# Gated cross-attention and gated feed-forward block with layer norms

A Trainium2 kernel in raw Bass, and a series of changes to it. Each change is traced through the code, then its result is given.

The kernel lays its work out as two lists of steps, a narrow one in split low precision and a wide one in fp32 that is there for inputs the narrow one does not cover. Each engine walks the same list and executes the step kinds that belong to it: PE transposes and multiplies into PSUM banks, DVE and ACT empty the banks, Pool does part of the norms and splits, and SP moves data and stores rows. The `Plan` object numbers the steps of each kind and assigns PSUM banks, so that a wait can name the count a step must reach. Counting semaphores such as `pool_done`, `var_ready`, `rstd_ready`, `normed1` and `work_filled` order the engines, and `dve_done` orders DVE against itself.

## The inputs

The reference program's inputs, by name, type and shape:

~~~text
x: float32 [4, 512, 256]
ctx_2048: float32 [4, 512, 512]
mask_BxS2_ik0: int32 [4, 512]
g_xattn: float32 [1]
g_ffn: float32 [1]
L0_xattn_b: float32 [1]
L0_ffn_w_gate: int32 [768, 256]
L0_ffn_w_up: int32 [768, 256]
L0_ffn_w_down: int32 [256, 768]
~~~

## The kernel

This version passes the check below. Parts that the changes do not touch are left out, as marked.

~~~python
from contextlib import ExitStack
import concourse.bass as bass
from concourse import mybir
F32 = mybir.dt.float32
F16 = mybir.dt.float16
BF16 = mybir.dt.bfloat16
I32 = mybir.dt.int32
ALU = mybir.AluOpType
ACT = mybir.ActivationFunctionType
AX = mybir.AxisListType
P = 128
NH, DH = 8, 32
HG = P // DH
NG = NH // HG
NPART = 3
Q_BY_DMA = 4
N_BY_DMA = (1, 2, 3, 4)
LN_EPS = 1e-5
MASK_STEP = -1e30
W_SCALE = 1.0 / 127.0
W_LIMIT = 2047.0
H_SHRINK = 1.0 / 8.0
SQUARES = 512
WARM_UP = (8, 2, 4, 4, 9, 3)
K_LIMIT = 7500.0
SHUT_OUT = -42496.0
WIDE = "wide_"
class Plan:
    def __init__(self, steps, n_early, early_banks, banks, emptied_by):
        self.emptied_by = emptied_by
        self.nth, self.of_kind, self.fill, self.who, self.rank = {}, {}, {}, [], []
        self.banks, self.before, last = [], [], {}
        for place, step in enumerate(steps):
            kind = step[0].removeprefix(WIDE)
            assert step not in self.nth, step
            self.nth[step] = len(self.of_kind.setdefault(kind, []))
            self.of_kind[kind].append(step)
            engine = emptied_by_engine(kind, step)
            if engine is not None:
                n = self.fill[step] = len(self.who)
                choice = early_banks if place < n_early else banks
                bank = choice[n % len(choice)]
                self.banks.append(bank)
                self.before.append(last.get(bank))
                last[bank] = n
                self.who.append(engine)
                self.rank.append(self.who.count(engine))
    def bank(self, step):
        return self.banks[self.fill[step]]
    def filled(self, step):
        return self.fill[step] + 1
    def emptied(self, step):
        n = self.fill[step]
        return self.emptied_by[self.who[n]], self.rank[n]
    def last_user(self, step):
        n = self.before[self.fill[step]]
        return None if n is None else (self.emptied_by[self.who[n]], self.rank[n])
    def early_users(self, bank):
        mine = [n for n, b in enumerate(self.banks) if b == bank]
        return [(self.emptied_by[who], max(self.rank[n] for n in mine if self.who[n] == who))
                for who in self.emptied_by if any(self.who[n] == who for n in mine)]
def emptied_by_engine(kind, step):
    if kind in ("mask_t", "k_stack", "flag_sum", "row_max", "attn_t", "k_block"):
        return "dve"
    if kind in ("mask_rows", "max_t", "q_wide", "n_t"):
        return "act"
    if kind == "q_stack":
        return "dve" if step[1:] == (1, 1) else "act"
    if kind == "w_t":
        return "dve"
    if kind == "w_wide":
        return "act" if step[1] % 2 else "dve"
    return None
def norm1_on_pool(step):
    return step[0] == "norm1" and step[1] in (2, 3)
def narrow_steps(B, MT, NC):
# ... lines 77 to 91 left out
    LAG = 4
    def put(*what, when=True):
        steps.extend(what if when else ())
    downs = [0]
    def unit(n, lag=LAG):
        put(("hidden", *units[n % len(units)]), when=0 <= n < len(units))
        put(("h_split", *units[(n - 1) % len(units)]), when=0 <= n - 1 < len(units))
        for d in range(downs[0], min(n - lag + 1, len(units))):
            put(("down", *units[d]))
            put(("finish", d // MT), when=d % MT == MT - 1)
        downs[0] = max(downs[0], n - lag + 1)
    def product(n):
        put(("product", *units[n % len(units)]), when=0 <= n < len(units))
# ... lines 105 to 111 left out
        def scores(i):
            put(("scores", b, half, i // 2, c, i % 2))
        def chore():
            put(*(chores.pop(0) if chores else ()))
# ... lines 116 to 192 left out
def wide_steps(B, MT, NC):
    R = 2 * B
    steps = [("mask_parts",)]
    for b in range(B):
        steps += [("load", b)] + [(part, *w, 2 * b + h) for h in range(2) for part, w in (("stats", (1,)), ("norm1", ()))]
        steps += [("q_wide", b, g) for g in range(NG)] + [("mask_rows", b)]
        steps += [("k_block", b, c, g) for c in range(NC) for g in range(NG)]
# ... lines 200 to 209 left out
    for r in range(R):
        steps += [("stats", 2, r), ("norm2", r), ("n_t", r)]
        steps += [(kind, r, m) for m in range(MT) for kind in ("hidden", "product")]
        steps += [("down", r, m) for m in range(MT)] + [("finish", r)]
    return [(WIDE + s[0], *s[1:]) for s in steps]
def flamingo_block_kernel(nc, x, ctx, mask, g_xattn, g_ffn, attn_b, w_gate, w_up, w_down, out):
    B, S, D = x.shape
    SK = ctx.shape[1]
    HID = w_gate.shape[0]
    QT, NC, MT, KD = S // P, SK // P, HID // P, D // P
    LAST = NC - 1
    NT, R, SH = B * QT, 2 * B, S // 2
    assert (NH * DH, ctx.shape[2], D, QT, NC) == (D, 2 * D, 256, 4, 4)
    Q_SCALE_SQ = 1.0 / DH
    stack = ExitStack()
    with stack:
        def sb(name, shape, dt):
            return stack.enter_context(nc.sbuf_tensor(name, shape, dt))
        def sem(name):
            return stack.enter_context(nc.semaphore(name))
        x_sb = sb("x_sb", [P, NT, D], F32)
        kv = sb("kv", [P, B, 2 * D], F32)
        kv_rest = sb("kv_rest", [P, LAST, 2 * D], F32)
        NLB = 4
        norm32 = sb("norm32", [P, NLB, 2, D], F32)
        norm16 = sb("norm16", [P, 2, 2, 2, D], F16)
        q_parts = sb("q_parts", [P, NLB, 2 * NH, 2, 2, DH], F16)
        k_parts = sb("k_parts", [P, 2, NH, 2, 2, DH], F16)
        q_stacks = sb("q_stacks", [P, B, NH, S], F16)
        k_stacks = sb("k_stacks", [P, B, NH, P], F16)
        NPB = 8
# ... lines 241 to 247 left out
        NHB = 4
# ... lines 249 to 252 left out
        attn = sb("attn", [P, 2, D], F32)
        ident32 = sb("ident32", [P, P], F32)
        ident16 = sb("ident16", [P, P], F16)
        identb = sb("identb", [P, P], BF16)
        ones32 = sb("ones32", [P, 1], F32)
        sum_cols = sb("sum_cols", [P, NG, DH], F32)
        head_rows = sb("head_rows", [P, NH], BF16)
        max_sel = sb("max_sel", [P, NH, P], BF16)
        ones_b = sb("ones_b", [P, P], BF16)
        neg_half = sb("neg_half", [P, 2], F32)
        gates = sb("gates", [P, 3], F32)
        tanh_g = sb("tanh_g", [P, 2], F32)
        y_scale = sb("y_scale", [P, 1], F32)
        stats = sb("stats", [P, 2, 6], F32)
        mv = sb("mv", [P, NLB, 2, 2], F32)
        var_eps = sb("var_eps", [P, NLB, 2], F32)
        rstd = sb("rstd", [P, NLB, 2], F32)
        mask_raw = sb("mask_raw", [B * NC, P], I32)
        mask_f = sb("mask_f", [B * NC, P], F32)
        mask_k = sb("mask_k", [P, B * NC], F32)
        key_bias = sb("key_bias", [P, B * NC], F32)
        rest = sb("rest", [P, B * NC], F32)
        bias_parts = sb("bias_parts", [P, B * NC, NPART], BF16)
        bias_rows = sb("bias_rows", [P, B * NC, P], BF16)
        NSUMS = 3 * MT * D // SQUARES + 1
        square_sums = sb("square_sums", [P, NSUMS], F32)
        dump = sb("dump", [P, B, D], F32)
        NZERO = B * NC + NSUMS
        checks = sb("checks", [P, NZERO + B], F32)
        verdict = sb("verdict", [1, 4], F32)
        wide_flag = sb("wide_flag", [1, 1], I32)
        max_c = sb("max_c", [P, QT, NH, NC], F32)
        neg_max = sb("neg_max", [P, QT, NH], F32)
        max_rest = sb("max_rest", [P, QT, NH], F32)
        max_cols = sb("max_cols", [P, QT, P], BF16)
        max_rows = sb("max_rows", [P, 2, SH], BF16)
        recip = sb("recip", [P, 2, NH], F32)
        mask_row = sb("mask_row", [1, B, P], I32)
        bias_row = sb("bias_row", [P, B, P], BF16)
        exp_bias = sb("exp_bias", [P, B], F32)
        max_cols16 = sb("max_cols16", [P, QT, P], F16)
        max_rows16 = max_rows[:, :, :].rearrange("p n s -> p (n s)").bitcast(F16).rearrange("p (n s) -> p n s", n=2)
        last_mask = mask_k[:, :].rearrange("p (b c) -> p b c", c=NC)[:, :, LAST]
        max_sel16 = kv_rest[:, 0, :].bitcast(F16).rearrange("p (h k) -> p h k", h=NH)
        max_parts = max_cols[:, :, 0:NPART * NH].rearrange("p t (a h) -> p t a h", a=NPART)
        q_mem = q_stacks[:, :, :, :].rearrange("p b h s -> p (b h s)").bitcast(F32)
        k_blocks = q_mem[:, 0:NC * NH * P].rearrange("p (c h k) -> p c h k", c=NC, h=NH)
        q_wide = q_mem[:, NC * NH * P:NC * NH * P + NG * S].rearrange("p (g s) -> p g s", g=NG)
# ... lines 301 to 307 left out
        ps = stack.enter_context(nc.psum_tensor("ps", [P, 8, 512], F32))
        WORK, SCORES, O_BANK, HID_BANKS, Y_BANK = (0, 1), (2, 3), 4, (5, 6), 7
        def bank32(n):
            return ps[:, n, :]
        def bank16(n):
            return ps[:, n, :].bitcast(F16)
        def bankb(n):
            return ps[:, n, :].bitcast(BF16)
        def sums_at(wide):
            return bank32(HID_BANKS[0])[:, 0:SH] if wide else bank32(O_BANK)[:, SH:2 * SH]
        x_loaded = [sem(f"x_loaded{r}") for r in range(R)]
        kv_loaded = [sem(f"kv_loaded{b}") for b in range(B)]
        kv_rest_loaded = sem("kv_rest_loaded")
        mask_row_loaded, bias_row_ready = sem("mask_row_loaded"), sem("bias_row_ready")
        mask_loaded, gates_loaded = sem("mask_loaded"), sem("gates_loaded")
        w_loaded = [sem(f"w_loaded{i}") for i in range(3)]
        pool_done = sem("pool_done")
        CONSTS = 13 + NPART
        selector_ready = sem("selector_ready")
        zeros_written = sem("zeros_written")
        tanh_ready = sem("tanh_ready")
        dve_done = sem("dve_done")
        mask_cast, bias_split = sem("mask_cast"), sem("bias_split")
        key_bias_ready, exp_bias_ready = sem("key_bias_ready"), sem("exp_bias_ready")
        checks_made, squares_summed = sem("checks_made"), sem("squares_summed")
        flag_ready = sem("flag_ready")
        k_high, k_low = sem("k_high"), sem("k_low")
        var_ready, rstd_ready = sem("var_ready"), sem("rstd_ready")
        var_eps_ready = sem("var_eps_ready")
        normed1, normed2 = sem("normed1"), sem("normed2")
        norm_high, norm_low, q_doubled = sem("norm_high"), sem("norm_low"), sem("q_doubled")
        w_cast, w_wide_cast = sem("w_cast"), sem("w_wide_cast")
        work_filled = sem("work_filled")
        emptied_by = {"dve": sem("work_emptied_dve"), "act": sem("work_emptied_act")}
        max_split = sem("max_split")
        scores_filled, exp_done = sem("scores_filled"), sem("exp_done")
        o_summed, weighed, o_copied = sem("o_summed"), sem("weighed"), sem("o_copied")
        q_turned = {r: sem(f"q_turned{r}") for r in range(Q_BY_DMA, R)}
# ... lines 346 to 354 left out
        plan = Plan(narrow + wide, n_early, WORK + HID_BANKS, WORK, emptied_by)
        def ln_slot(kind, which, r):
            pre = WIDE if kind.startswith(WIDE) else ""
            return plan.nth[pre + "stats", which, r] % NLB
        def norm_before(kind, which, r):
            pre = WIDE if kind.startswith(WIDE) else ""
            place = plan.nth[pre + "stats", which, r]
            return None if place < NLB else plan.of_kind["stats"][place - NLB]
        def wait_normed(eng, stats_step):
            kind, which, r = stats_step
            step = (kind.replace("stats", f"norm{which}"), r)
            if step in plan.nth:
                eng.wait_ge(normed1 if which == 1 else normed2, plan.nth[step] + 1)
        def wait_norm_used(eng, kind, which, r):
            before = norm_before(kind, which, r)
            if before is None:
                return
            k, w, p = before
            if not k.startswith(WIDE):
                if ("low", w, p) in plan.nth:
                    eng.wait_ge(norm_low, plan.nth["low", w, p] + 1)
            elif w == 1:
                if (WIDE + "q_wide", p // 2, NG - 1) in plan.nth:
                    eng.wait_ge(work_filled, plan.filled((WIDE + "q_wide", p // 2, NG - 1)))
            else:
                eng.wait_ge(work_filled, plan.filled((WIDE + "n_t", p)))
        def norm_parts(step):
            kind, which, r = step
            slot = ln_slot(kind, which, r)
            if which == 2:
                n = r % 2
                return norm32[:, slot, :, :], norm16[:, n, :, 0, :], norm16[:, n, :, 1, :]
            full = norm32[:, slot, :, :].rearrange("p t (h d) -> p (t h) d", h=NH)
            return full, q_parts[:, r % NLB, :, 0, 0, :], q_parts[:, r % NLB, :, 0, 1, :]
        def key_parts(b):
            full = kv[:, b, 0:D].rearrange("p (h d) -> p h d", h=NH).unsqueeze(2).to_broadcast((P, NH, 2, DH))
            return full, k_parts[:, b % 2, :, 0, :, :], k_parts[:, b % 2, :, 1, :, :]
        def mask_blocks(step, table):
            return table.rearrange("p (b c) k -> p b c k", c=NC)[:, step[1], :, :]
        def chunk_kv(b, c):
            return kv[:, b, :] if c == LAST else kv_rest[:, c, :]
        def q_stack_out(step):
            _, b, qt = step
            return (q_stacks[:, b, :, qt * P:(qt + 1) * P],
                    bank16(plan.bank(step)).rearrange("p (h k) -> p h k", h=NH))
        def weights_out(step):
            w, half = divmod(step[1], 2)
            got = bank16(plan.bank(step))[:, 0:MT * P].rearrange("p (m k) -> p m k", m=MT)
            if w < 2:
                return w_gu_t[:, w, half, :].rearrange("p (m k) -> p m k", m=MT), got
            return w_d_t[:, :, half * P:(half + 1) * P], got
        def wide_weights_out(step):
            wh, part = divmod(step[1], 2)
            w, half = divmod(wh, 2)
            M2 = MT // 2
            got = bank32(plan.bank(step))[:, 0:M2 * P].rearrange("p (m k) -> p m k", m=M2)
            if w < 2:
                return (w_gu_t32[:, w, half, part * M2 * P:(part + 1) * M2 * P]
                        .rearrange("p (m k) -> p m k", m=M2), got)
            return w_d_t32[:, part * M2:(part + 1) * M2, half * P:(half + 1) * P], got
        block = stack.enter_context(nc.Block())
        def load_x(eng, r):
            eng.dma_start(x_sb[:, 2 * r:2 * r + 2, :],
                          x[r // 2, (r % 2) * SH:(r % 2 + 1) * SH, :].rearrange("(t p) d -> p t d", p=P)
                          ).then_inc(x_loaded[r], 16)
        def load_kv(eng, b):
            eng.dma_start(kv[:, b, :], ctx[b, LAST * P:SK, :]).then_inc(kv_loaded[b], 16)
# ... lines 422 to 440 left out
            def store_rows(r, done):
                sp.dma_start(out[r // 2, (r % 2) * SH:(r % 2 + 1) * SH, :].rearrange("(t p) d -> p t d", p=P),
                             x_sb[:, 2 * r:2 * r + 2, :]).then_inc(done, 16)
            def run(steps):
                for step in steps:
                    kind = step[0].removeprefix(WIDE)
                    if kind == "n_turn":
                        r = step[1]
                        sp.wait_ge(norm_high, plan.nth["high", 2, r] + 1)
                        sp.wait_ge(norm_low, plan.nth["low", 2, r] + 1)
                        if r >= 2:
                            sp.wait_ge(hid_filled, (r - 1) * MT)
                        sp.dma_start_transpose(
                            n_t16[:, r % 2, :, :, :].rearrange("p t k s -> p (t k) s"),
                            norm16[:, r % 2, :, :, :].rearrange("p t l d -> p (t l d)")).then_inc(n_turned[r], 16)
                    elif kind == "q_turn":
                        r = step[1]
                        sp.wait_ge(q_doubled, r + 1)
                        for t in range(2):
                            qt = 2 * (r % 2) + t
                            sp.dma_start_transpose(
                                q_stacks[:, r // 2, :, qt * P:(qt + 1) * P],
                                q_parts[:, r % NLB, t * NH:(t + 1) * NH, :, :, :].rearrange("p h a l d -> p (h a l d)")
                            ).then_inc(q_turned[r], 16)
                    elif kind == "load":
                        b = step[1]
                        for r in (2 * b, 2 * b + 1):
                            load_x(sp, r)
                        if b >= 1:
                            used = plan.nth[WIDE + "weigh_d", b - 1, 1, NG - 1, NC - 1]
                            sp.wait_ge(weighed, used + 1)
                        sp.dma_start(kv_rest[:, :, :], ctx[b, 0:LAST * P, :].rearrange("(c p) d -> p c d", p=P)
                                     ).then_inc(kv_rest_loaded, 16)
                    elif kind == "finish":
                        r = step[1]
                        sp.wait_ge(y_read, plan.nth[step] + 1)
                        store_rows(r, stored)
# ... lines 478 to 484 left out
                sp.wait_ge(stored, 16 * (R - 1))
                run(wide[:-1])
                sp.wait_ge(stored, 32 * (R - 1))
            sp.wait_ge(last_finished, 1)
            store_rows(R - 1, last_stored)
            sp.wait_ge(last_stored, 16)
            sp.wait_ge(stored, 16 * (R - 1))
        @block.gpsimd
        def _(pool):
            for m in (bias_row[:, :, :], ident32[:, :], ident16[:, :], identb[:, :], sum_cols[:, :, :]):
                pool.memset(m, 0.0).then_inc(pool_done, 1)
            pool.memset(neg_half[:, :], -0.5).then_inc(pool_done, 1)
            pool.memset(ones32[:, :], 1.0).then_inc(pool_done, 1)
            pool.memset(ones_b[:, :], 1.0).then_inc(pool_done, 1)
            pool.memset(head_rows[:, :], 0.0).then_inc(pool_done, 1)
            pool.wait_ge(pool_done, 9)
            for m in (ident32, ident16, identb):
                pool.affine_select(out=m[:, :], in_=m[:, :], compare_op=ALU.not_equal, fill=1.0, base=0,
                                   pattern=[[-1, P]], channel_multiplier=1).then_inc(pool_done, 1)
            pool.affine_select(out=sum_cols[:, :, :], in_=sum_cols[:, :, :], compare_op=ALU.not_equal, fill=1.0,
                               base=0, pattern=[[-1, NG], [1, DH]], channel_multiplier=0).then_inc(pool_done, 1)
            for part in range(NPART):
                if part:
                    pool.wait_ge(pool_done, 13 + part)
                pool.affine_select(out=head_rows[:, :], in_=head_rows[:, :], compare_op=ALU.not_equal, fill=1.0,
                                   base=-NH * part, pattern=[[-1, NH]], channel_multiplier=1).then_inc(pool_done, 1)
            def run(steps):
                for step in steps:
                    kind = step[0].removeprefix(WIDE)
                    if kind == "stats":
                        place = plan.nth[step]
                        pool.wait_ge(var_ready, place + 1)
                        pool.tensor_scalar(var_eps[:, place % NLB, :], mv[:, place % NLB, :, 1], LN_EPS,
                                           1.0 / Q_SCALE_SQ if step[1] == 1 else 1.0, ALU.add, ALU.mult
                                           ).then_inc(var_eps_ready, 1)
                        pool.wait_ge(var_eps_ready, place + 1)
                        pool.tensor_tensor(rstd[:, place % NLB, :], var_eps[:, place % NLB, :], neg_half[:, :],
                                           ALU.pow).then_inc(rstd_ready, 1)
                    elif kind == "norm1" and norm1_on_pool(step):
                        r = step[1]
                        slot = ln_slot(step[0], 1, r)
                        pool.wait_ge(rstd_ready, plan.nth[step[0].replace("norm1", "stats"), 1, r] + 1)
                        wait_norm_used(pool, step[0], 1, r)
                        pool.wait_ge(normed1, plan.nth[step])
                        for i in range(2):
                            ins = pool.tensor_scalar(norm32[:, slot, i, :], x_sb[:, 2 * r + i, :],
                                                     mv[:, slot, i, 0:1], rstd[:, slot, i:i + 1],
                                                     ALU.subtract, ALU.mult)
                        ins.then_inc(normed1, 1)
                    elif kind == "norm2":
                        r = step[1]
                        slot = ln_slot(step[0], 2, r)
                        pre = step[0].replace("norm2", "stats")
                        pool.wait_ge(rstd_ready, plan.nth[pre, 2, r] + 1)
                        wait_norm_used(pool, step[0], 2, r)
                        for i in range(2):
                            ins = pool.tensor_scalar(norm32[:, slot, i, :], x_sb[:, 2 * r + i, :],
                                                     mv[:, slot, i, 0:1], rstd[:, slot, i:i + 1],
                                                     ALU.subtract, ALU.mult)
                        ins.then_inc(normed2, 1)
                    elif kind == "low":
                        pool.wait_ge(norm_high, plan.nth["high", step[1], step[2]] + 1)
                        full, high, low = norm_parts(step)
                        pool.tensor_tensor(low, full, high, ALU.subtract).then_inc(norm_low, 1)
                    elif kind == "k_parts" and step[1]:
                        b = step[1]
                        pool.wait_ge(k_high, b + 1)
                        full, high, low = key_parts(b)
                        pool.tensor_tensor(low, full, high, ALU.subtract).then_inc(k_low, 1)
                    elif kind == "attn_t":
                        n = plan.nth[step]
                        t = step[1] * QT + step[2]
                        pool.wait_ge(*plan.emptied(step))
                        pool.tensor_tensor(x_sb[:, t, :], x_sb[:, t, :], attn[:, n % 2, :],
                                           ALU.add).then_inc(x1_ready, 1)
                    elif kind == "h_split":
                        _, r, m = step
                        n = r * MT + m
                        pool.wait_ge(h_high, n + 1)
                        pool.tensor_tensor(h16[:, r % 2, m, 1, :], h32[:, n % NHB, :], h16[:, r % 2, m, 0, :],
                                           ALU.subtract).then_inc(h_low, 1)
            run(narrow)
            pool.wait_ge(flag_ready, 1)
# ... lines 568 to 572 left out
        def _(act):
            act.dma_start(mask_row[:, :, :], mask[:, LAST * P:SK].unsqueeze(0)).then_inc(mask_row_loaded, 16)
            act.dma_start(mask_raw[:, :], mask.rearrange("b (c k) -> (b c) k", k=P)).then_inc(mask_loaded, 16)
            act.wait_ge(pool_done, CONSTS)
            act.activation(max_sel16[:, :, :], head_rows[:, :].unsqueeze(2).to_broadcast((P, NH, P)), ACT.Copy
                           ).then_inc(selector_ready, 1)
            def run(steps):
                for step in steps:
                    kind, is_wide = step[0].removeprefix(WIDE), step[0].startswith(WIDE)
                    if kind == "high":
                        _, which, r = step
                        wait_normed(act, ("stats", which, r))
                        old = r - (NLB if which == 1 else 2)
                        if old >= 0:
# ... lines 587 to 612 left out
                    elif kind == "squares":
# ... lines 614 to 623 left out
                        else:
                            for b in range(B):
                                act.wait_ge(kv_loaded[b], 16)
                            act.activation(dump[:, :, :], kv[:, :, 0:D], ACT.Square, scale=W_LIMIT / K_LIMIT,
                                           accum_out=square_sums[:, i:i + 1]).then_inc(squares_summed, 1)
                    elif kind == "q_wide":
# ... lines 630 to 640 left out
                                           ACT.Copy).then_inc(emptied_by["act"], 1)
                    elif kind == "scores":
                        b, c, j = step[1], step[4], plan.nth[step]
                        act.wait_ge(scores_filled, j + 1)
                        act.wait_ge(key_bias_ready if is_wide else exp_bias_ready, 1)
                        if j >= NPB:
                            act.wait_ge(weighed, (j - NPB) // 2 + 1)
                        n = b * NC + c
                        act.activation(probs[:, j % NPB, :], bank32(SCORES[j % 2]), ACT.Exp,
                                       bias=key_bias[:, n:n + 1] if is_wide else exp_bias[:, b:b + 1]
                                       ).then_inc(exp_done, 1)
                    elif kind == "o_copy":
                        _, b, half, g = step
                        n = plan.nth[step]
                        act.wait_ge(o_summed, n + 1)
                        if n >= 2 * NG and g == 0:
                            pb, ph = plan.of_kind["o_copy"][n - 2 * NG][1:3]
                            pre = plan.of_kind["o_copy"][n - 2 * NG][0].replace("o_copy", "attn_t")
                            if (pre, pb, 2 * ph + 1) in plan.nth:
                                act.wait_ge(work_filled, plan.filled((pre, pb, 2 * ph + 1)))
# ... lines 661 to 664 left out
                        else:
                            last = (step[0].replace("o_copy", "weigh_d"), b, half, g, LAST)
                            act.wait_ge(weighed, plan.nth[last] + 1)
                            if is_wide:
# ... lines 669 to 675 left out
                    elif kind == "n_t":
                        r = step[1]
                        act.wait_ge(work_filled, plan.filled(step))
                        if r >= 2:
                            act.wait_ge(hid_filled, plan.nth[step[0].replace("n_t", "hidden"), r - 2, MT - 1] + 1)
                        if is_wide:
                            act.activation(n_t32[:, r % 2, :, :].rearrange("p k (t s) -> p k t s", t=2),
# ... lines 683 to 688 left out
                    elif kind == "hidden":
# ... lines 690 to 693 left out
                        act.activation(tanh_h[:, n % 2, :], bank32(HID_BANKS[n % 2])[:, 0:SH], ACT.Tanh,
                                       scale=0.5 * W_SCALE).then_inc(tanh_done, 1)
                    elif kind == "h_split":
                        _, r, m = step
# ... lines 698 to 709 left out
        def _(dve):
            count = [0]
            def mine(ins):
                ins.then_inc(dve_done, 1)
                count[0] += 1
            def wait_mine():
                dve.wait_ge(dve_done, count[0])
            def mask_steps(step):
                dve.wait_ge(work_filled, plan.filled(step))
                dve.tensor_copy(mask_k[:, :], bank32(plan.bank(step))[:, 0:B * NC]).then_inc(emptied_by["dve"], 1)
                dve.wait_ge(*plan.emptied(step))
                mine(dve.tensor_scalar(exp_bias[:, :], last_mask, -1.0, 1.0, ALU.mult, ALU.add))
                mine(dve.tensor_scalar(checks[:, 0:B * NC], mask_k[:, :], 0.0, None, ALU.not_equal))
                mine(dve.tensor_scalar(checks[:, NZERO:NZERO + B], last_mask, 1.0, None, ALU.is_ge))
                wait_mine()
                mine(dve.scalar_tensor_tensor(
                    out=checks[:, 0:B * NC].rearrange("p (b c) -> p b c", c=NC)[:, :, LAST], in0=last_mask, scalar=0.0,
                    in1=last_mask, op0=ALU.not_equal, op1=ALU.not_equal))
            def exp_bias_steps():
                dve.wait_ge(gates_loaded, 48)
                mine(dve.tensor_scalar(exp_bias[:, :], exp_bias[:, :], MASK_STEP, gates[:, 2:3], ALU.mult, ALU.add))
                wait_mine()
                dve.tensor_scalar(exp_bias[:, :], exp_bias[:, :], gates[:, 2:3], 0.0, ALU.subtract, ALU.min
                                  ).then_inc(exp_bias_ready, 1)
            def mask_parts_steps():
# ... lines 735 to 744 left out
                wait_mine()
                mine(dve.tensor_copy(bias_parts[:, :, 1], rest[:, :]))
                wait_mine()
                dve.tensor_tensor(bias_parts[:, :, 2], rest[:, :], bias_parts[:, :, 1], ALU.subtract
                                  ).then_inc(bias_split, 1)
            def finish_rows(r, place, done):
                dve.wait_ge(down_done, MT * (place + 1))
                rows = x_sb[:, 2 * r:2 * r + 2, :]
                dve.scalar_tensor_tensor(out=rows, in0=bank32(Y_BANK).rearrange("p (t d) -> p t d", t=2),
                                         scalar=y_scale[:, 0:1], in1=rows, op0=ALU.mult, op1=ALU.add
                                         ).then_inc(done, 1)
            def run(steps):
                for step in steps:
                    kind, is_wide = step[0].removeprefix(WIDE), step[0].startswith(WIDE)
                    if kind == "stats":
                        _, which, r = step
                        place = plan.nth[step]
                        slot = place % NLB
                        if which == 1:
                            dve.wait_ge(x_loaded[r], 32 if is_wide else 16)
                        else:
                            attn_t = (step[0].replace("stats", "attn_t"), r // 2, 2 * (r % 2) + 1)
                            dve.wait_ge(x1_ready, plan.nth[attn_t] + 1)
                        before = norm_before(*step)
                        if before is not None:
                            wait_normed(dve, before)
                        if place:
                            dve.wait_ge(var_ready, place)
                        for i in range(2):
                            mine(dve.bn_stats(stats[:, i, :], x_sb[:, 2 * r + i, :]))
                        wait_mine()
                        for i in range(2):
                            ins = dve.bn_aggr(mv[:, slot, i, :], stats[:, i, :])
                        ins.then_inc(var_ready, 1)
                    elif kind == "norm1" and not norm1_on_pool(step):
                        r = step[1]
                        slot = ln_slot(step[0], 1, r)
                        dve.wait_ge(rstd_ready, plan.nth[step[0].replace("norm1", "stats"), 1, r] + 1)
                        wait_norm_used(dve, step[0], 1, r)
                        if plan.nth[step]:
                            dve.wait_ge(normed1, plan.nth[step])
                        for i in range(2):
                            ins = dve.tensor_scalar(norm32[:, slot, i, :], x_sb[:, 2 * r + i, :],
                                                    mv[:, slot, i, 0:1], rstd[:, slot, i:i + 1],
                                                    ALU.subtract, ALU.mult)
                        ins.then_inc(normed1, 1)
                    elif kind == "dup":
                        r = step[1]
                        dve.wait_ge(norm_low, plan.nth["low", 1, r] + 1)
                        src, dst = (q_parts[:, r % NLB, :, a, :, :].rearrange("p h l d -> p h (l d)")
                                    for a in range(2))
                        dve.tensor_copy(dst, src).then_inc(q_doubled, 1)
                    elif kind == "bias_row":
                        dve.wait_ge(pool_done, 9)
                        dve.wait_ge(mask_row_loaded, 16)
                        dve.tensor_scalar(bias_row[0:1, :, :], mask_row[:, :, :], -SHUT_OUT, SHUT_OUT, ALU.mult, ALU.add
                                          ).then_inc(bias_row_ready, 1)
                    elif kind == "mask_cast":
                        dve.wait_ge(mask_loaded, 16)
                        dve.tensor_copy(mask_f[:, :], mask_raw[:, :]).then_inc(mask_cast, 1)
                    elif kind == "mask_t":
                        mask_steps(step)
                    elif kind == "exp_bias":
                        exp_bias_steps()
                    elif kind == "mask_parts":
                        mask_parts_steps()
                    elif kind == "k_rest":
                        b = step[1]
                        dve.wait_ge(k_high, b + 1)
                        full, high, low = key_parts(b)
                        dve.tensor_tensor(low, full, high, ALU.subtract).then_inc(k_low, 1)
                    elif kind == "k_parts":
                        b = step[1]
                        dve.wait_ge(kv_loaded[b], 16)
                        full, high, _ = key_parts(b)
                        if b >= 2:
                            dve.wait_ge(work_filled, plan.filled(("k_stack", b - 2)))
                        dve.tensor_scalar(high, full, K_LIMIT, -K_LIMIT, ALU.min, ALU.max).then_inc(k_high, 1)
                    elif kind == "w_cast":
                        i = step[1]
# ... lines 825 to 891 left out
                    elif kind == "max_split":
# ... lines 893 to 907 left out
                        dve.tensor_tensor(max_parts[:, qts, 2, :], max_rest[:, qts, :], max_parts[:, qts, 1, :],
                                          ALU.subtract).then_inc(max_split, 1)
                    elif kind == "attn_t":
                        n = plan.nth[step]
# ... lines 912 to 920 left out
                        dve.scalar_tensor_tensor(
                            out=attn[:, n % 2, :].rearrange("p (h d) -> p h d", d=DH),
                            in0=got[:, 0:NG * P].rearrange("p (h d) -> p h d", d=DH), scalar=tanh_g[:, 0:1],
                            in1=recip[:, n % 2, :].unsqueeze(2).to_broadcast((P, NH, DH)),
                            op0=ALU.mult, op1=ALU.mult).then_inc(emptied_by["dve"], 1)
                    elif kind == "product":
                        _, r, m = step
# ... lines 928 to 941 left out
                        dve.scalar_tensor_tensor(out=dst, in0=got[:, SH:2 * SH],
                                                 scalar=0.5 * W_SCALE * W_SCALE * H_SHRINK, in1=gated[:, n % 2, :],
                                                 op0=ALU.mult, op1=ALU.mult).then_inc(h_made, 1)
                    elif kind == "finish":
                        r = step[1]
# ... lines 947 to 966 left out
        def _(pe):
            pe.wait_ge(pool_done, CONSTS)
            def open_work(step):
                last = plan.last_user(step)
                if last is not None:
                    pe.wait_ge(*last)
                return plan.bank(step)
            def run(steps):
                for step in steps:
# ... lines 976 to 1034 left out
                    elif kind == "q_wide":
                        _, b, g = step
                        n = open_work(step)
                        pe.wait_ge(normed1, plan.nth[of("norm1"), 2 * b + 1] + 1)
                        for qt in range(QT):
                            slot = ln_slot(step[0], 1, 2 * b + qt // 2)
# ... lines 1041 to 1043 left out
                    elif kind == "k_block":
# ... lines 1045 to 1047 left out
                        pe.wait_ge(kv_loaded[b], 16)
                        pe.transpose(bank32(n)[:, 0:P], chunk_kv(b, c)[:, g * P:(g + 1) * P], ident32[:, :]
                                     ).then_inc(work_filled, 1)
                    elif kind == "row_max":
                        _, b, c, qt, g = step
                        n = open_work(step)
                        if is_wide:
# ... lines 1055 to 1057 left out
                            pe.matmul(bank32(n), q_wide[:, g, qt * P:(qt + 1) * P],
                                      k_blocks[:, c, g * HG:(g + 1) * HG, :], start=True, stop=False,
                                      skip_group_check=True)
                        else:
# ... lines 1062 to 1065 left out
                            pe.wait_ge(*plan.emptied(("k_stack", b)))
                            for j in range(HG):
                                h = g * HG + j
                                pe.matmul(bank32(n)[:, j * P:(j + 1) * P], q_stacks[:, b, h, qt * P:(qt + 1) * P],
                                          k_stacks[:, b, h, :], start=(j == 0), stop=False, skip_group_check=True)
                        if is_wide:
                            ones, rows = ones_b[:, :], bias_rows[:, b * NC + c, :].unsqueeze(1).to_broadcast((P, HG, P))
                        else:
                            pe.wait_ge(bias_row_ready, 1)
                            ones, rows = ones_b[:, :], bias_row[:, b, :].unsqueeze(1).to_broadcast((P, HG, P))
                        pe.matmul(bank32(n), ones, rows, start=False, stop=True, skip_group_check=True
                                  ).then_inc(work_filled, 1)
                    elif kind == "max_t":
                        n = open_work(step)
                        h = step[1]
                        if is_wide:
                            pe.wait_ge(max_split, plan.nth[WIDE + "max_split", h] + 1)
                        else:
                            pe.wait_ge(*plan.emptied(("row_max", h // 2, LAST, 2 * (h % 2) + 1, NG - 1)))
                        for t in range(2):
                            at = slice(t * P, (t + 1) * P)
                            if is_wide:
                                ins = pe.transpose(bankb(n)[:, at], max_cols[:, 2 * (h % 2) + t, :], identb[:, :])
                            else:
                                ins = pe.transpose(bank16(n)[:, at], max_cols16[:, 2 * (h % 2) + t, :], ident16[:, :])
                        ins.then_inc(work_filled, 1)
                    elif kind == "scores":
                        _, b, half, g, c, pair = step
                        j = plan.nth[step]
                        if j == 0 or is_wide:
                            pe.wait_ge(selector_ready, 2 if is_wide else 1)
                        if j >= 2:
                            pe.wait_ge(exp_done, j - 1)
                        pe.wait_ge(*plan.emptied((of("max_t"), 2 * b + half)))
                        rows = plan.nth[of("max_t"), 2 * b + half] % 2
                        at = slice(half * SH, (half + 1) * SH)
                        for i in range(2):
# ... lines 1103 to 1114 left out
                    elif kind in ("weigh_o", "weigh_d"):
# ... lines 1116 to 1118 left out
                        j0 = plan.nth[of("scores"), b, half, g, c, 0]
                        pe.wait_ge(exp_done, j0 + 2)
                        if first or not values:
                            before = plan.nth[of("o_copy"), b, half, g]
# ... lines 1123 to 1230 left out
_INS = ['x', 'ctx_2048', 'mask_BxS2_ik0', 'g_xattn', 'g_ffn', 'L0_xattn_b', 'L0_ffn_w_gate', 'L0_ffn_w_up',
        'L0_ffn_w_down']
_OUTS = [((4, 512, 256), 'float32')]
def kernel(**inputs):
# ... lines 1235 to 1240 left out
    for name in _INS:
        a = _np.ascontiguousarray(inputs[name])
        arrays[f"in_{name}_dram"] = a
        args.append(nc.dram_tensor(f"in_{name}_dram", a.shape, _mybir.dt.from_np(a.dtype), kind="ExternalInput").ap())
    for i, (shape, dtype) in enumerate(_OUTS):
        dt = _mybir.dt.from_np(_np.dtype(dtype))
        args.append(nc.dram_tensor(f"out_{i}_dram", shape, dt, kind="ExternalOutput").ap())
# ... lines 1248 to 1252 left out
~~~

## The check

Each version is built for the chip and then run in the instruction-level simulator with its race detector on. The run must end, and the outputs must be finite and agree with the reference within bounds. A version can fail by a data race (a PSUM bank conflict among them), a semaphore race, a deadlock, NaN or inf, wrong values, a read of memory that it has not written, or a refusal by the build. The simulator fills memory that was never written with NaN and refuses most reads of bytes that still belong to an earlier tile.

## Change 1, to the kernel above

~~~diff
--- before.py
+++ after.py
@@ -493,11 +493,10 @@
         def _(pool):
             for m in (bias_row[:, :, :], ident32[:, :], ident16[:, :], identb[:, :], sum_cols[:, :, :]):
                 pool.memset(m, 0.0).then_inc(pool_done, 1)
-            pool.memset(neg_half[:, :], -0.5).then_inc(pool_done, 1)
             pool.memset(ones32[:, :], 1.0).then_inc(pool_done, 1)
             pool.memset(ones_b[:, :], 1.0).then_inc(pool_done, 1)
             pool.memset(head_rows[:, :], 0.0).then_inc(pool_done, 1)
-            pool.wait_ge(pool_done, 9)
+            pool.wait_ge(pool_done, 8)
             for m in (ident32, ident16, identb):
                 pool.affine_select(out=m[:, :], in_=m[:, :], compare_op=ALU.not_equal, fill=1.0, base=0,
                                    pattern=[[-1, P]], channel_multiplier=1).then_inc(pool_done, 1)
~~~

The change deletes the Pool memset that fills `neg_half` with -0.5 and lowers the Pool's first wait on `pool_done` from 9 to 8. Two things are to be checked: whether the remaining increments of `pool_done` reach every count still waited for, `13 + part` and `CONSTS` included, and whether `neg_half` holds -0.5 when the `ALU.pow` of a `stats` step reads it.

The Pool block now issues five memsets in its loop and three more for `ones32`, `ones_b` and `head_rows`. That is 8 increments, which `pool.wait_ge(pool_done, 8)` matches. Three `affine_select` calls on the identities and one on `sum_cols` bring the count to 12. Part 0 of the `head_rows` loop has no wait and brings it to 13.

Part 1 first executes `pool.wait_ge(pool_done, 13 + part)`, a wait for 14. Pool has issued 13 increments, and its 14th belongs to the `affine_select` that stands behind this wait in its own program. Pool stops there for good. PE and ACT stand at their waits for `CONSTS`, which is still 16. DVE's `norm1` waits for `rstd_ready`, which Pool's `stats` step raises after the loop it cannot leave.

The deleted memset was also what gave `neg_half` its -0.5, a second fault. The `ALU.pow` that reads it belongs to `run(narrow)`, behind the stuck loop, so that read is never reached and the kernel deadlocks first.

Verdict: it deadlocks.

Result: the version deadlocked.

~~~text
DeadlockException: Deadlock detected!
simulate(): machine quiescent with 40 timeline(s) still parked — deadlock:
  core 0 I-190: parked on SemWait { wait: SyncWait { sync_type: semaphore, id: 120, ant_name: Some("pool_done"), wait_mode: sem_ge_imm, wait_value: Some(14), wait_reg: None }, receive_overhead_ns: 8 }
  core 0 I-1992: parked on SemWait { wait: SyncWait { sync_type: semaphore, id: 135, ant_name: Some("rstd_ready"), wait_mode: sem_ge_imm, wait_value: Some(1), wait_reg: None }, receive_overhead_ns: 7 }
  core 0 I-1993: parked on DeviceAcquire { device: Engine { engine: DVE, component: WAIT_STAGE }, role: OTHER, parts: DeviceParts { mask: 65535, mode: 0 } }
  core 0 I-1995: parked on DeviceAcquire { device: Engine { engine: DVE, component: WAIT_STAGE }, role: OTHER, parts: DeviceParts { mask: 65535, mode: 0 } }
[cut]
~~~

## Change 2, to the kernel above

~~~diff
--- before.py
+++ after.py
@@ -1,3 +1,4 @@
+import math
 from contextlib import ExitStack
 import concourse.bass as bass
 from concourse import mybir
@@ -22,8 +23,8 @@
 H_SHRINK = 1.0 / 8.0
 SQUARES = 512
 WARM_UP = (8, 2, 4, 4, 9, 3)
-K_LIMIT = 7500.0
-SHUT_OUT = -42496.0
+K_LIMIT = 4000.0
+SHUT_OUT = -131072.0
 WIDE = "wide_"
 class Plan:
     def __init__(self, steps, n_early, early_banks, banks, emptied_by):
@@ -220,7 +221,7 @@
     LAST = NC - 1
     NT, R, SH = B * QT, 2 * B, S // 2
     assert (NH * DH, ctx.shape[2], D, QT, NC) == (D, 2 * D, 256, 4, 4)
-    Q_SCALE_SQ = 1.0 / DH
+    Q_SCALE = 1.0 / math.sqrt(DH)
     stack = ExitStack()
     with stack:
         def sb(name, shape, dt):
@@ -259,14 +260,13 @@
         head_rows = sb("head_rows", [P, NH], BF16)
         max_sel = sb("max_sel", [P, NH, P], BF16)
         ones_b = sb("ones_b", [P, P], BF16)
-        neg_half = sb("neg_half", [P, 2], F32)
         gates = sb("gates", [P, 3], F32)
         tanh_g = sb("tanh_g", [P, 2], F32)
         y_scale = sb("y_scale", [P, 1], F32)
         stats = sb("stats", [P, 2, 6], F32)
         mv = sb("mv", [P, NLB, 2, 2], F32)
-        var_eps = sb("var_eps", [P, NLB, 2], F32)
         rstd = sb("rstd", [P, NLB, 2], F32)
+        neg_half = sb("neg_half", [P, 2], F32)
         mask_raw = sb("mask_raw", [B * NC, P], I32)
         mask_f = sb("mask_f", [B * NC, P], F32)
         mask_k = sb("mask_k", [P, B * NC], F32)
@@ -322,7 +322,7 @@
         mask_loaded, gates_loaded = sem("mask_loaded"), sem("gates_loaded")
         w_loaded = [sem(f"w_loaded{i}") for i in range(3)]
         pool_done = sem("pool_done")
-        CONSTS = 13 + NPART
+        CONSTS = 12 + NPART
         selector_ready = sem("selector_ready")
         zeros_written = sem("zeros_written")
         tanh_ready = sem("tanh_ready")
@@ -333,7 +333,6 @@
         flag_ready = sem("flag_ready")
         k_high, k_low = sem("k_high"), sem("k_low")
         var_ready, rstd_ready = sem("var_ready"), sem("rstd_ready")
-        var_eps_ready = sem("var_eps_ready")
         normed1, normed2 = sem("normed1"), sem("normed2")
         norm_high, norm_low, q_doubled = sem("norm_high"), sem("norm_low"), sem("q_doubled")
         w_cast, w_wide_cast = sem("w_cast"), sem("w_wide_cast")
@@ -493,11 +492,10 @@
         def _(pool):
             for m in (bias_row[:, :, :], ident32[:, :], ident16[:, :], identb[:, :], sum_cols[:, :, :]):
                 pool.memset(m, 0.0).then_inc(pool_done, 1)
-            pool.memset(neg_half[:, :], -0.5).then_inc(pool_done, 1)
             pool.memset(ones32[:, :], 1.0).then_inc(pool_done, 1)
             pool.memset(ones_b[:, :], 1.0).then_inc(pool_done, 1)
             pool.memset(head_rows[:, :], 0.0).then_inc(pool_done, 1)
-            pool.wait_ge(pool_done, 9)
+            pool.wait_ge(pool_done, 8)
             for m in (ident32, ident16, identb):
                 pool.affine_select(out=m[:, :], in_=m[:, :], compare_op=ALU.not_equal, fill=1.0, base=0,
                                    pattern=[[-1, P]], channel_multiplier=1).then_inc(pool_done, 1)
@@ -505,7 +503,7 @@
                                base=0, pattern=[[-1, NG], [1, DH]], channel_multiplier=0).then_inc(pool_done, 1)
             for part in range(NPART):
                 if part:
-                    pool.wait_ge(pool_done, 13 + part)
+                    pool.wait_ge(pool_done, 12 + part)
                 pool.affine_select(out=head_rows[:, :], in_=head_rows[:, :], compare_op=ALU.not_equal, fill=1.0,
                                    base=-NH * part, pattern=[[-1, NH]], channel_multiplier=1).then_inc(pool_done, 1)
             def run(steps):
@@ -514,12 +512,7 @@
                     if kind == "stats":
                         place = plan.nth[step]
                         pool.wait_ge(var_ready, place + 1)
-                        pool.tensor_scalar(var_eps[:, place % NLB, :], mv[:, place % NLB, :, 1], LN_EPS,
-                                           1.0 / Q_SCALE_SQ if step[1] == 1 else 1.0, ALU.add, ALU.mult
-                                           ).then_inc(var_eps_ready, 1)
-                        pool.wait_ge(var_eps_ready, place + 1)
-                        pool.tensor_tensor(rstd[:, place % NLB, :], var_eps[:, place % NLB, :], neg_half[:, :],
-                                           ALU.pow).then_inc(rstd_ready, 1)
+                        pool.tensor_tensor(rstd[:, place % NLB, :], mv[:, place % NLB, :, 1], neg_half[:, :], ALU.pow).then_inc(rstd_ready, 1)
                     elif kind == "norm1" and norm1_on_pool(step):
                         r = step[1]
                         slot = ln_slot(step[0], 1, r)
@@ -647,8 +640,8 @@
                             act.wait_ge(weighed, (j - NPB) // 2 + 1)
                         n = b * NC + c
                         act.activation(probs[:, j % NPB, :], bank32(SCORES[j % 2]), ACT.Exp,
-                                       bias=key_bias[:, n:n + 1] if is_wide else exp_bias[:, b:b + 1]
-                                       ).then_inc(exp_done, 1)
+                                       bias=key_bias[:, n:n + 1] if is_wide else exp_bias[:, b:b + 1],
+                                       scale=Q_SCALE).then_inc(exp_done, 1)
                     elif kind == "o_copy":
                         _, b, half, g = step
                         n = plan.nth[step]
@@ -768,8 +761,6 @@
                         before = norm_before(*step)
                         if before is not None:
                             wait_normed(dve, before)
-                        if place:
-                            dve.wait_ge(var_ready, place)
                         for i in range(2):
                             mine(dve.bn_stats(stats[:, i, :], x_sb[:, 2 * r + i, :]))
                         wait_mine()
@@ -795,7 +786,7 @@
                                     for a in range(2))
                         dve.tensor_copy(dst, src).then_inc(q_doubled, 1)
                     elif kind == "bias_row":
-                        dve.wait_ge(pool_done, 9)
+                        dve.wait_ge(pool_done, 8)
                         dve.wait_ge(mask_row_loaded, 16)
                         dve.tensor_scalar(bias_row[0:1, :, :], mask_row[:, :, :], -SHUT_OUT, SHUT_OUT, ALU.mult, ALU.add
                                           ).then_inc(bias_row_ready, 1)
~~~

The change drops `var_eps` and its `LN_EPS` step, moves the query scale into the `ACT.Exp` of `scores`, removes the `neg_half` memset and a `var_ready` wait, lowers `pool_done` counts, and alters `K_LIMIT` and `SHUT_OUT`. Two things are to be checked: whether `neg_half` holds -0.5 when `ALU.pow` reads it, and whether `bn_stats` overwrites `stats` only after the previous `bn_aggr` has read it.

`neg_half` is still allocated by `sb("neg_half", [P, 2], F32)`, but the line that filled it, `pool.memset(neg_half[:, :], -0.5)`, is deleted. Pool's program before `run(narrow)` is printed whole: memsets of `bias_row`, the three identities, `sum_cols`, `ones32`, `ones_b` and `head_rows`, then the `affine_select` calls. The counts agree: 8 after the memsets, 12 after four selects, waits for 13 and 14 in parts 1 and 2, and 15 for `CONSTS`. Pool therefore reaches `run(narrow)`. Once `var_ready` is 1, its `ALU.pow` takes all of `neg_half` as exponent, and those bytes were never written.

`stats` is one buffer, and without the `var_ready` wait a step with `which == 1` itself leaves nothing but DVE's queue between the previous `bn_aggr` and its own `bn_stats`. The Trainium skill's VectorE page has the next op start after a pipeline flush, yet adds that an op that is not held starts earlier, so it does not settle this order. The verdict does not rest on it: the first `ALU.pow` needs only the first step's `bn_aggr` calls. Losing `LN_EPS` alters values only. The read of `neg_half` at the first `stats` step is what breaks.

Verdict: it reads memory that it has not written, or goes out of bounds.

Result: the version read memory that it had not written, or went out of bounds.

~~~text
RuntimeError: Attempt to read data for sbuf tensor neg_half (id: 41) accessed memory that's uninitialized
~~~

## Change 3, to the kernel above

~~~diff
--- before.py
+++ after.py
@@ -267,6 +267,7 @@
         mv = sb("mv", [P, NLB, 2, 2], F32)
         var_eps = sb("var_eps", [P, NLB, 2], F32)
         rstd = sb("rstd", [P, NLB, 2], F32)
+        neg_mean = sb("neg_mean", [P, NLB, 2], F32)
         mask_raw = sb("mask_raw", [B * NC, P], I32)
         mask_f = sb("mask_f", [B * NC, P], F32)
         mask_k = sb("mask_k", [P, B * NC], F32)
@@ -333,7 +334,6 @@
         flag_ready = sem("flag_ready")
         k_high, k_low = sem("k_high"), sem("k_low")
         var_ready, rstd_ready = sem("var_ready"), sem("rstd_ready")
-        var_eps_ready = sem("var_eps_ready")
         normed1, normed2 = sem("normed1"), sem("normed2")
         norm_high, norm_low, q_doubled = sem("norm_high"), sem("norm_low"), sem("q_doubled")
         w_cast, w_wide_cast = sem("w_cast"), sem("w_wide_cast")
@@ -514,10 +514,6 @@
                     if kind == "stats":
                         place = plan.nth[step]
                         pool.wait_ge(var_ready, place + 1)
-                        pool.tensor_scalar(var_eps[:, place % NLB, :], mv[:, place % NLB, :, 1], LN_EPS,
-                                           1.0 / Q_SCALE_SQ if step[1] == 1 else 1.0, ALU.add, ALU.mult
-                                           ).then_inc(var_eps_ready, 1)
-                        pool.wait_ge(var_eps_ready, place + 1)
                         pool.tensor_tensor(rstd[:, place % NLB, :], var_eps[:, place % NLB, :], neg_half[:, :],
                                            ALU.pow).then_inc(rstd_ready, 1)
                     elif kind == "norm1" and norm1_on_pool(step):
@@ -528,8 +524,8 @@
                         pool.wait_ge(normed1, plan.nth[step])
                         for i in range(2):
                             ins = pool.tensor_scalar(norm32[:, slot, i, :], x_sb[:, 2 * r + i, :],
-                                                     mv[:, slot, i, 0:1], rstd[:, slot, i:i + 1],
-                                                     ALU.subtract, ALU.mult)
+                                                     neg_mean[:, slot, i:i + 1], rstd[:, slot, i:i + 1],
+                                                     ALU.add, ALU.mult)
                         ins.then_inc(normed1, 1)
                     elif kind == "norm2":
                         r = step[1]
@@ -539,8 +535,8 @@
                         wait_norm_used(pool, step[0], 2, r)
                         for i in range(2):
                             ins = pool.tensor_scalar(norm32[:, slot, i, :], x_sb[:, 2 * r + i, :],
-                                                     mv[:, slot, i, 0:1], rstd[:, slot, i:i + 1],
-                                                     ALU.subtract, ALU.mult)
+                                                     neg_mean[:, slot, i:i + 1], rstd[:, slot, i:i + 1],
+                                                     ALU.add, ALU.mult)
                         ins.then_inc(normed2, 1)
                     elif kind == "low":
                         pool.wait_ge(norm_high, plan.nth["high", step[1], step[2]] + 1)
@@ -768,14 +764,17 @@
                         before = norm_before(*step)
                         if before is not None:
                             wait_normed(dve, before)
-                        if place:
-                            dve.wait_ge(var_ready, place)
                         for i in range(2):
                             mine(dve.bn_stats(stats[:, i, :], x_sb[:, 2 * r + i, :]))
                         wait_mine()
                         for i in range(2):
-                            ins = dve.bn_aggr(mv[:, slot, i, :], stats[:, i, :])
-                        ins.then_inc(var_ready, 1)
+                            mine(dve.bn_aggr(mv[:, slot, i, :], stats[:, i, :]))
+                        wait_mine()
+                        if which == 2 or norm1_on_pool((step[0].replace("stats", "norm1"), r)):
+                            dve.tensor_scalar(neg_mean[:, slot, :], mv[:, slot, :, 0], -1.0, None, ALU.mult)
+                        dve.tensor_scalar(var_eps[:, slot, :], mv[:, slot, :, 1], LN_EPS,
+                                          1.0 / Q_SCALE_SQ if which == 1 else 1.0, ALU.add, ALU.mult
+                                          ).then_inc(var_ready, 1)
                     elif kind == "norm1" and not norm1_on_pool(step):
                         r = step[1]
                         slot = ln_slot(step[0], 1, r)
~~~

The change moves the `var_eps` computation from Pool to the Vector engine and has Pool's norms add a new `neg_mean` instead of subtracting the mean in `mv`. Two things are to be checked: whether every `neg_mean` slot that Pool reads is written and complete before `rstd_ready` admits the read, and whether `bn_stats` cannot overwrite `stats` before the previous `bn_aggr` finishes, without the removed `var_ready` wait.

Pool reads `neg_mean` in `norm2` and in `norm1` steps where `norm1_on_pool` holds, which are the narrow ones with r of 2 or 3. DVE writes it under `which == 2 or norm1_on_pool((step[0].replace("stats", "norm1"), r))`, the same set, at `place % NLB`, the slot that `ln_slot` returns. The `var_eps` write follows and carries the `var_ready` increment. The Trainium skill's PSUM page states that VectorE's queue is strict FIFO, and the kernel before the change already let an increment on the second of two `bn_aggr` calls stand for both, so the increment covers both writes. Pool waits for `place + 1`, runs `ALU.pow`, raises `rstd_ready`, and the norm waits on that. Reuse four places later stands behind `wait_normed(dve, before)`, which waits for the norm that read the slot. Every read is covered.

`stats` is one buffer. A step passes two `bn_stats` and two `bn_aggr` through `mine`, 4 increments of `dve_done`, and the second `wait_mine()` requires all four. The next step's `bn_stats` is behind that wait, so no `bn_aggr` is still reading. The same wait completes `mv` before the two `tensor_scalar` calls read it.

Verdict: it passes the check.

Result: the version passed the check.

## Change 4, on top of change 3

~~~diff
--- before.py
+++ after.py
@@ -289,7 +289,7 @@
         max_rows = sb("max_rows", [P, 2, SH], BF16)
         recip = sb("recip", [P, 2, NH], F32)
         mask_row = sb("mask_row", [1, B, P], I32)
-        bias_row = sb("bias_row", [P, B, P], BF16)
+        bias_row = sb("bias_row", [1, B, P], BF16)
         exp_bias = sb("exp_bias", [P, B], F32)
         max_cols16 = sb("max_cols16", [P, QT, P], F16)
         max_rows16 = max_rows[:, :, :].rearrange("p n s -> p (n s)").bitcast(F16).rearrange("p (n s) -> p n s", n=2)
@@ -323,7 +323,7 @@
         mask_loaded, gates_loaded = sem("mask_loaded"), sem("gates_loaded")
         w_loaded = [sem(f"w_loaded{i}") for i in range(3)]
         pool_done = sem("pool_done")
-        CONSTS = 13 + NPART
+        CONSTS = 12 + NPART
         selector_ready = sem("selector_ready")
         zeros_written = sem("zeros_written")
         tanh_ready = sem("tanh_ready")
@@ -491,13 +491,13 @@
             sp.wait_ge(stored, 16 * (R - 1))
         @block.gpsimd
         def _(pool):
-            for m in (bias_row[:, :, :], ident32[:, :], ident16[:, :], identb[:, :], sum_cols[:, :, :]):
+            for m in (ident32[:, :], ident16[:, :], identb[:, :], sum_cols[:, :, :]):
                 pool.memset(m, 0.0).then_inc(pool_done, 1)
             pool.memset(neg_half[:, :], -0.5).then_inc(pool_done, 1)
             pool.memset(ones32[:, :], 1.0).then_inc(pool_done, 1)
             pool.memset(ones_b[:, :], 1.0).then_inc(pool_done, 1)
             pool.memset(head_rows[:, :], 0.0).then_inc(pool_done, 1)
-            pool.wait_ge(pool_done, 9)
+            pool.wait_ge(pool_done, 8)
             for m in (ident32, ident16, identb):
                 pool.affine_select(out=m[:, :], in_=m[:, :], compare_op=ALU.not_equal, fill=1.0, base=0,
                                    pattern=[[-1, P]], channel_multiplier=1).then_inc(pool_done, 1)
@@ -505,7 +505,7 @@
                                base=0, pattern=[[-1, NG], [1, DH]], channel_multiplier=0).then_inc(pool_done, 1)
             for part in range(NPART):
                 if part:
-                    pool.wait_ge(pool_done, 13 + part)
+                    pool.wait_ge(pool_done, 12 + part)
                 pool.affine_select(out=head_rows[:, :], in_=head_rows[:, :], compare_op=ALU.not_equal, fill=1.0,
                                    base=-NH * part, pattern=[[-1, NH]], channel_multiplier=1).then_inc(pool_done, 1)
             def run(steps):
@@ -794,9 +794,8 @@
                                     for a in range(2))
                         dve.tensor_copy(dst, src).then_inc(q_doubled, 1)
                     elif kind == "bias_row":
-                        dve.wait_ge(pool_done, 9)
                         dve.wait_ge(mask_row_loaded, 16)
-                        dve.tensor_scalar(bias_row[0:1, :, :], mask_row[:, :, :], -SHUT_OUT, SHUT_OUT, ALU.mult, ALU.add
+                        dve.tensor_scalar(bias_row[:, :, :], mask_row[:, :, :], -SHUT_OUT, SHUT_OUT, ALU.mult, ALU.add
                                           ).then_inc(bias_row_ready, 1)
                     elif kind == "mask_cast":
                         dve.wait_ge(mask_loaded, 16)
@@ -1071,7 +1070,7 @@
                             ones, rows = ones_b[:, :], bias_rows[:, b * NC + c, :].unsqueeze(1).to_broadcast((P, HG, P))
                         else:
                             pe.wait_ge(bias_row_ready, 1)
-                            ones, rows = ones_b[:, :], bias_row[:, b, :].unsqueeze(1).to_broadcast((P, HG, P))
+                            ones, rows = ones_b[0:1, :], bias_row[:, b, :].unsqueeze(1).to_broadcast((1, HG, P))
                         pe.matmul(bank32(n), ones, rows, start=False, stop=True, skip_group_check=True
                                   ).then_inc(work_filled, 1)
                     elif kind == "max_t":
~~~

The change shrinks `bias_row` to one partition, drops its memset, lowers the `pool_done` counts by one, and adds the bias by a matmul over one row of `ones_b`. Two things are to be checked: whether every wait on `pool_done` matches the increments now made before it, and whether the one-row matmul adds the same bias to all 128 partitions of the `row_max` bank.

Pool's loop now has four memsets, and `neg_half`, `ones32`, `ones_b` and `head_rows` add four: 8 increments against a wait for 8. Four `affine_select` calls make 12, and part 0 of `head_rows` makes 13. Part 1 waits for `12 + part`, 13, and raises the count to 14; part 2 waits for 14 and raises it to 15. `CONSTS` is 12 + 3, so PE and ACT pass. DVE's `bias_row` step no longer waits on `pool_done`, because its `tensor_scalar` writes the whole `[1, B, P]` tile behind `mask_row_loaded`, leaving no memset to follow. Each count is met exactly.

The Trainium skill's TensorE page gives a matmul as `lhsT.T @ rhs`. Here `lhsT` is `ones_b[0:1, :]`, 1 by 128, and `rhs` is one row of 4 x 128 columns, so each of the 128 output partitions receives 1 times the row across 512 columns, one bank. In the version it starts from, rows 1 to 127 of `bias_row` were zero and contributed nothing. PE waits for `bias_row_ready` first, and `start=False` adds to the scores, so the sum is unchanged.

Verdict: it passes the check.

Result: the version passed the check.
